# A change to a kernel

A Trainium2 kernel in raw Bass. Each change is traced through the code before it is run; then its result is given, and at the end why.

## The inputs

The reference program's inputs, by name, type and shape:

~~~text
x: float32 [32, 100, 256]
ctx_1024: float32 [32, 361, 256]
L0_xattn_Wq: float32 [256, 256]
L0_xattn_bq: float32 [256]
L0_xattn_Wkv: float32 [256, 512]
L0_xattn_bkv: float32 [512]
L0_ffn_centroids: float32 [8, 256]
L0_ffn_ln_g: float32 [8, 256]
L0_ffn_ln_b: float32 [8, 256]
L0_ffn_w1: float32 [8, 1024, 256]
L0_ffn_b1: float32 [8, 1024]
L0_ffn_w2: float32 [8, 256, 1024]
L0_ffn_b2: float32 [8, 256]
L1_xattn_Wq: float32 [256, 256]
L1_xattn_bq: float32 [256]
L1_xattn_Wk: float32 [256, 256]
L1_xattn_bk: float32 [256]
L1_xattn_Wv: float32 [256, 256]
L1_xattn_bv: float32 [256]
L1_xattn_Wo: float32 [256, 256]
L1_xattn_bo: float32 [256]
L1_xattn_g0: float32 [256]
L1_xattn_b0: float32 [256]
L1_xattn_g1: float32 [256]
L1_xattn_b1: float32 [256]
L1_ffn_Wg: float32 [8, 256]
L1_ffn_W1: float32 [8, 1024, 256]
L1_ffn_b1: float32 [8, 1024]
L1_ffn_Wo: float32 [256, 512]
L1_ffn_bo: float32 [256]
~~~

## The kernel

This version passes the check below. Parts that the changes do not touch are left out, as marked.

~~~python
from contextlib import ExitStack
import concourse.bass as bass
from concourse import mybir
ALU = mybir.AluOpType
ACT = mybir.ActivationFunctionType
F32 = mybir.dt.float32
BF16 = mybir.dt.bfloat16
F32R = mybir.dt.float32r
I32 = mybir.dt.int32
AX_X = mybir.AxisListType.X
NB, LQ, LK, D = 32, 100, 361, 256
DC = D // 128
LKP = LK + LK % 2
KTILES = [(0, 121), (121, 120), (241, 120)]
E = 8
F = 1024
FC = F // 128
GH = F // 2
TOK = NB * LQ
# ... lines 20 to 22 left out
NT0 = slot_tiles(TOK)
NT1 = slot_tiles(2 * TOK)
NTMAX = 64
class Batch:
    def __init__(self, r, p, low):
        self.r, self.p, self.low = r, p, low
# ... lines 29 to 51 left out
def stage_semaphore(nc, sems, name):
    sems.append(nc.alloc_semaphore(name=name))
    return sems[-1]
def end_stage(nc, sems):
    nc.clear_and_free_semaphores(sems)
    nc.all_engine_barrier()
class Links:
    def __init__(self, engine, sem):
        self.engine, self.sem, self.base, self.n = engine, sem, 0, 0
# ... lines 61 to 64 left out
def attention(nc, layer, t, env):
# ... lines 66 to 68 left out
    PER = DC * HT
# ... lines 70 to 72 left out
    NP = H // 2
# ... lines 74 to 77 left out
    X = env["X"]
# ... lines 79 to 83 left out
        rows, chunk, m = place(pos)
        return (chunk * 128 + rows.start) // HD + m
    POS = {head_at(pos): pos for pos in range(H)}
    sems = []
    with ExitStack() as ctx:
        def sb(name, shape, dt=F32):
            return ctx.enter_context(nc.sbuf_tensor(tag + name, shape, dt))
        def sem(name):
            return stage_semaphore(nc, sems, tag + name)
# ... lines 93 to 96 left out
        ident = sb("ident", [128, 128])
# ... lines 98 to 108 left out
        xT = sb("xT", [128, DC, LQ])
# ... lines 110 to 139 left out
        keep = sb("keep", [LQ, D])
        rows = sb("rows", [128, DC, E])
        if layer == 1:
            wo = sb("wo", [128, DC, D])
# ... lines 144 to 209 left out
        dve_turns = sem("dve_turns")
        pool_turns = env["pool_turns"]
# ... lines 212 to 220 left out
        gidx_ready = sem("gidx_ready")
        first = [(bq, t["bq"]), (bk, t["bk"]), (ident, t["ident"]), (wq, t["wq"]), (wv, t["wv"])]
# ... lines 223 to 231 left out
        block = ctx.enter_context(nc.Block())
        @block.sync
        def _(sp):
            def load(b):
                if b.low >= 2:
                    sp.wait_ge(cl_ready, b.count(1, -1))
                sp.dma_start(ct[b.p][:], t["ctx"][bass.ds(b.at, 1)].rearrange("o p c k -> p (o c) k")
                             ).then_inc(ct_loaded[b.p], 16)
# ... lines 240 to 270 left out
        def _(pe):
# ... lines 272 to 320 left out
            def score_rows(b, j):
# ... lines 322 to 325 left out
                for half in range(2):
                    rows, chunk, m = place(half * NP + j)
# ... lines 328 to 336 left out
            def scores(b, s):
# ... lines 338 to 346 left out
                for r in range(GROUPS):
                    rows = place(PER * r)[0]
                    nc.tensor.matmul(ST[0:n, r, 0:PER * LQ], ones_bf[rows, 0:n], MXM[rows, :, :, :],
                                     start=True, stop=False)
                for k, (K, Q) in enumerate(((KT[b.p], QM[b.p]), (KT[b.p], QL), (KL[b.p], QM[b.p]))):
                    for t in range(0, PER, HT):
                        for r in range(GROUPS):
                            rows, chunk, _ = place(PER * r + t)
# ... lines 355 to 367 left out
            def out_transposes(b, out, routed):
# ... lines 369 to 373 left out
                if routed:
                    src = keep if layer else xp
# ... lines 376 to 460 left out
        def _(act):
# ... lines 462 to 514 left out
            def projected(b):
# ... lines 516 to 518 left out
                for h in range(DC):
                    last = nc.scalar.activation(qf[:, h, :], M0[:, h * LQ:(h + 1) * LQ], ACT.Identity,
                                                bias=bq[:, h:h + 1])
# ... lines 522 to 596 left out
        def _(pool):
# ... lines 598 to 639 left out
            def gather(b):
                if b.low >= 2:
                    pool.wait_ge(x2_done, b.count(1, -1))
                wait_apart()
                nc.gpsimd.tensor_copy(gidx[b.p][:], env["slots"][:, bass.ds(b.at, 1)]).then_inc(gidx_ready, 1)
                pool.wait_ge(gidx_ready, b.count(1, 1))
                wait_apart()
                nc.gpsimd.indirect_dma_start(yg[b.p][:], None, t["ys"], bass.IndirectOffsetOnAxis(gidx[b.p][:], 0)
                                             ).then_inc(yg_loaded[b.p], 16)
# ... lines 649 to 663 left out
            def masked_low(b):
# ... lines 665 to 672 left out
                nc.gpsimd.tensor_tensor(
                    QL[:], qf[:].unsqueeze(2).to_broadcast([128, DC, HT, LQ]),
                    mask[:].unsqueeze(1).unsqueeze(3).to_broadcast([128, DC, HT, LQ]), ALU.mult).then_inc(ql_ready, 1)
            def masked_max(b):
# ... lines 677 to 679 left out
                nc.gpsimd.tensor_tensor(
                    MXM[:], mxT[:].unsqueeze(2).to_broadcast([128, DC, HT, LQ]),
                    mask_bf[:].unsqueeze(1).unsqueeze(3).to_broadcast([128, DC, HT, LQ]), ALU.mult).then_inc(mxm_ready, 1)
            def residual1(b):
                row = X[:, bass.ds(b.at, 1), :].rearrange("q o d -> q (o d)")
                pool.wait_ge(o3_ready, b.count(1, 1))
                nc.gpsimd.tensor_tensor(row, row, o3[:], ALU.add).then_inc(x3_ready, 1)
# ... lines 687 to 742 left out
        def _(dve):
            V_ = nc.vector
            link = Links(dve, dve_own[0])
            def wait_apart():
                dve.sem_inc(dve_turns, 1)
            def norm_stats(k, b, src):
# ... lines 749 to 754 left out
                V_.tensor_scalar(ve[k][:], mv[k][:, 1:2], LN_EPS, None, ALU.add).then_inc(var_ready[k], 1)
# ... lines 756 to 759 left out
            def input_stats(b):
                if layer == 1:
                    dve.wait_ge(yg_loaded[b.p], b.r * 16 + 16)
                    V_.scalar_tensor_tensor(xrow(b), yg[b.p][:], env["alpha"][:, bass.ds(b.at, 1)], xrow(b),
                                            ALU.mult, ALU.add).then_inc(x2_done, 1)
                    dve.wait_ge(x2_done, b.count(1, 1))
                norm_stats(0, b, xrow(b))
            def masked_queries(b):
# ... lines 768 to 770 left out
                V_.tensor_tensor(
                    QM[b.p][:], qf[:].unsqueeze(2).to_broadcast([128, DC, HT, LQ]),
                    mask[:].unsqueeze(1).unsqueeze(3).to_broadcast([128, DC, HT, LQ]), ALU.mult).then_inc(qm_ready, 1)
# ... lines 774 to 788 left out
            def normalise(b):
# ... lines 790 to 794 left out
                V_.tensor_tensor(o[:].rearrange("q (h d) -> q h d", h=H), mm[:, :, 0:HD],
                                 rs[:].unsqueeze(2).to_broadcast([LQ, H, HD]), ALU.mult).then_inc(norm_read, 1)
            def residual(b):
# ... lines 798 to 806 left out
                V_.tensor_tensor(o[:], o[:], qtok[b.p][:], ALU.add).then_inc(qtok_used, 1)
# ... lines 808 to 812 left out
            def shifted(out, k, shift):
                return V_.scalar_tensor_tensor(out, out, rstd[k][:], shift, ALU.mult, ALU.add)
# ... lines 815 to 818 left out
            def tail1c(b):
                rstd_of(1, b)
                shifted(o1[:], 1, b0b[:]).then_inc(o1_ready, 1)
# ... lines 822 to 837 left out
            def end1(b, part):
                if part == 0:
                    rstd_of(2, b)
                    shifted(o3[:], 2, b1b[:]).then_inc(o3_ready, 1)
# ... lines 842 to 901 left out
    end_stage(nc, sems)
# ... lines 903 to 908 left out
        link.sem, link.base, link.n = own[1], (i - LOOP_FROM // 2) * per, 0
# ... lines 910 to 912 left out
    link.sem, link.base, link.n = own[2], 0, 0
# ... lines 914 to 916 left out
def routing(nc, layer, t, env):
    NT = (NT0, NT1)[layer]
    tag = f"r{layer}_"
    BE = NB * E
    sems = []
    with ExitStack() as ctx:
        def sb(name, shape, dt=F32):
            return ctx.enter_context(nc.sbuf_tensor(tag + name, shape, dt))
        def sem(name):
            return stage_semaphore(nc, sems, tag + name)
        before = sb("before", [LQ, LQ])
# ... lines 928 to 948 left out
        tile_i = sb("tile_i", [LQ, NB], I32)
        row_i = sb("row_i", [LQ, NB], I32)
        row_no = sb("row_no", [LQ, 128])
        seq_no = sb("seq_no", [LQ, NB])
        tok_no = sb("tok_no", [LQ, 1])
        in_row = [sb(f"in_row{k}", [LQ, NB, 128], BF16) for k in range(layer + 1)]
# ... lines 955 to 960 stand in the diff
        loaded = sem("loaded")
        own = sem("own")
        act_ready = sem("act_ready")
        act_done = sem("act_done")
        mask_ready = sem("mask_ready")
        counted = sem("counted")
# ... lines 967 to 973 stand in the diff
        AFF = env["aff"]
        @block.sync
        def _(sp):
            for dst, src in consts:
# ... lines 978 to 989 stand in the diff
            if layer == 0:
                nc.scalar.activation(env["alpha"][:], top[:], ACT.Sigmoid).then_inc(act_done, 1)
            else:
                nc.scalar.activation(pr[:], w[:], ACT.Exp).then_inc(act_done, 1)
        @block.tensor
        def _(pe):
            pe.wait_ge(mask_ready, 1)
            nc.tensor.matmul(PS[0:LQ, 0, 0:BE], before[:], MM[:].rearrange("q b e -> q (b e)"),
                             start=True, stop=True)
            nc.tensor.matmul(PS[:, 1, 0:BE], ones[:], MM[:].rearrange("q b e -> q (b e)"),
                             start=True, stop=True).then_inc(counted, 1)
            for k in range(layer + 1):
                pe.wait_ge(slots_ready, k + 1)
                for b in range(NB):
                    last = nc.tensor.matmul(PS[:, 2, 0:3 * NT], in_row[k][:, b, :],
                                            in_tile[k][:, b].rearrange("q a j -> q (a j)"),
                                            start=(k == 0 and b == 0), stop=(k == layer and b == NB - 1))
            last.then_inc(listed, 1)
        @block.vector
        def _(dve):
# ... lines 1010 to 1021 left out
            dve.wait_ge(loaded, 16 * len(consts))
# ... lines 1023 to 1028 left out
            else:
# ... lines 1030 to 1041 left out
                V_.tensor_tensor(den[:], val[0][:], val[1][:], ALU.add).then_inc(mask_ready, 1)
# ... lines 1043 to 1045 left out
                for k in range(2):
                    V_.tensor_tensor(env["share"][k][:], val[k][:], den[:], ALU.mult).then_inc(share_ready, 1)
                dve.wait_ge(share_ready, 2)
# ... lines 1049 to 1062 left out
            link(V_.tensor_copy(env["tile_e"][:], fl[:]))
# ... lines 1064 to 1067 left out
            for k in range(layer + 1):
# ... lines 1069 to 1080 left out
                V_.tensor_tensor(in_tile[k][:, :, 0, :], in_tile[k][:, :, 2, :],
                                 seq_no[:].unsqueeze(2).to_broadcast([LQ, NB, NT]), ALU.mult)
                V_.tensor_scalar(in_tile[k][:, :, 1, :], in_tile[k][:, :, 2, :], tok_no[:], None, ALU.mult
                                 ).then_inc(slots_ready, 1)
                dve.wait_ge(slots_ready, k + 1)
            dve.wait_ge(listed, 1)
            link(V_.tensor_copy(seq_f[:], PS[:, 2, 0:NT]))
# ... lines 1088 to 1095 stand in the diff
            link(V_.tensor_copy(env["toks"][:, 0:NT], tok_f[:]))
# ... lines 1097 to 1111 stand in the diff
            return ctx.enter_context(nc.sbuf_tensor(tag + name, shape, dt))
        def sem(name):
# ... lines 1114 to 1138 stand in the diff
        PH = ctx.enter_context(nc.psum_tensor(tag + "PH", [128, 2, 512], F32))
        PT = ctx.enter_context(nc.psum_tensor(tag + "PT", [128, 2, 4, 128], F32))
        PY = ctx.enter_context(nc.psum_tensor(tag + "PY", [128, 512], F32))
        small_loaded = sem("small_loaded")
        turns = env["pool_turns"]
        idx_ready = sem("idx_ready")
        rows_loaded = sem("rows_loaded")
# ... lines 1146 to 1188 stand in the diff
            with sp.Fori(0, NT // 2) as i:
                for p in range(2):
                    store(i * 2 + p, p, i)
            if NT % 2:
                store(NT - 1, 0, NT // 2)
            sp.wait_ge(y_stored[0], 16 * ((NT + 1) // 2))
            sp.wait_ge(y_stored[1], 16 * (NT // 2))
        @block.gpsimd
        def _(pool):
            def gather(j, first):
                if not first:
                    pool.wait_ge(x_ps, j)
                pool.sem_inc(turns, 1)
                nc.gpsimd.tensor_copy(gidx[:], env["toks"][:, bass.ds(j, 1)]).then_inc(idx_ready, 1)
                pool.wait_ge(idx_ready, j + 1)
# ... lines 1204 to 1253 stand in the diff
        def _(pe):
            def rows(j, first):
                pe.wait_ge(rows_loaded, j * 16 + 16)
                if not first:
                    pe.wait_ge(xT_ready, j)
                for c in range(DC):
                    last = nc.tensor.transpose(PX[:, c * 128:(c + 1) * 128], xs[:, c * 128:(c + 1) * 128], ident[:])
                last.then_inc(x_ps, 1)
            def up(j, first):
# ... lines 1263 to 1269 stand in the diff
                        last = nc.tensor.matmul(PH[:, h, :], xT[:, c, :], rhs, start=(c == 0), stop=(c == DC - 1))
                last.then_inc(h_ps, 1)
            def turn(j, first):
# ... lines 1273 to 1315 stand in the diff
            pe.wait_ge(env["second_loaded"], SECOND)
            down(0, True)
            with pe.Fori(1, NT - 2) as j:
                turn(j, False)
                up(j + 1, False)
                rows(j + 2, False)
                down(j, False)
            turn(NT - 2, False)
            up(NT - 1, False)
            down(NT - 2, False)
            turn(NT - 1, False)
            down(NT - 1, False)
# ... lines 1328 to 1354 stand in the diff
                tile(j, False)
        @block.vector
# ... lines 1357 to 1374 stand in the diff
                dve.wait_ge(hT_ps, j + 1)
                if not first:
                    dve.wait_ge(y_ps, j)
                for g in range(4, G):
# ... lines 1379 to 1461 stand in the diff
            return ctx.enter_context(nc.sbuf_tensor(name, shape, dt))
        X = sb("X", [LQ, NB, D])
        affs = sb("affs", [LQ, NB, E])
        alpha = sb("alpha", [LQ, NB])
        share = [sb(f"share{k}", [LQ, NB]) for k in range(2)]
        slots = [sb(f"slots{k}", [LQ, NB], I32) for k in range(2)]
# ... lines 1468 to 1483 stand in the diff
            attention(nc, layer, {**consts, **io, **mine}, env)
            env["slots"] = slots
            mine = {n[3:]: a for n, a in t.items() if n.startswith(f"E{layer}_")}
            with ExitStack() as inner:
                if layer == 0:
                    second = inner.enter_context(nc.sbuf_tensor("w2", [128, E, FC, D], F32))
                    env["second"] = [(second[:, e], mine["w2"][:, e]) for e in range(E)]
                else:
                    second = inner.enter_context(nc.sbuf_tensor("b1_rows", [128, E, F], F32))
# ... lines 1493 to 1502 stand in the diff
    q = np.arange(LQ)
    rows = np.ones((128, 1), np.float32)
    return {
        "ident": np.eye(128, dtype=np.float32),
        "before": (q[:, None] < q[None, :]).astype(np.float32),
# ... lines 1508 to 1514 stand in the diff
        "A0_mask": (p[:, None] % ROWS // 16 == np.arange(ROWS // 16)[None, :]).astype(np.float32),
    }
def layouts(a):
    import numpy as np
    def chunks(w):
        return w.reshape(-1, 128, w.shape[-1]).transpose(1, 0, 2)
    def columns(v):
        return v.reshape(-1, 128).T
# ... lines 1523 to 1558 left out
~~~

## The check

Each version is built for the chip and then run in the instruction-level simulator with its race detector on. The run must end, and the outputs must be finite and agree with the reference within bounds. A version can fail by a data race, a semaphore race, a deadlock, NaN or inf, wrong values, a read of memory that it has not written, or a refusal by the build. The simulator fills memory that was never written with NaN and refuses most reads of bytes that still belong to an earlier tile. The race detector takes semaphore waits and drains, with what follows from them, as order. Queue order serves between TensorE's matmuls and transposes, except in the row-tile case below; on another engine it does not order a compute instruction's write after an earlier compute instruction's read, whatever the distance. It also counts as data races, when nothing orders them, two engines on one PSUM bank and 32-partition quadrant, reads included; two matmuls from different row tiles of one tiling mode into one bank and quadrant; and two Pool instructions in which different Q7 cores both read or both write the same 16 partitions, the cores being counted from each operand's start partition. A wait on an engine's compute instruction covers its earlier compute instructions. Most reads of SBUF or PSUM bytes last written under another tensor's name are refused, padding included.

## Change 1, to the kernel above

~~~diff
--- before.py
+++ after.py
@@ -955,6 +955,7 @@
         in_tile = [sb(f"in_tile{k}", [LQ, NB, 3, NT], BF16) for k in range(layer + 1)]
         tok_f = sb("tok_f", [128, NT])
         seq_f = sb("seq_f", [128, NT])
+        pair_f = sb("pair_f", [128, NT])
         second = sb("second_choice", [128, NT])
         spare = sb("spare", [128, 1])
         PS = ctx.enter_context(nc.psum_tensor(tag + "PS", [128, 3, 512], F32))
@@ -967,7 +968,6 @@
         slots_ready = sem("slots_ready")
         listed = sem("listed")
         share_ready = sem("share_ready")
-        shares_stored = sem("shares_stored")
         consts = [(before, t["before"]), (pref, t["pref"]), (starts, t["starts"]), (tile_no, t["tile_no"]),
                   (row_no, t["row_no"]), (seq_no, t["seq_no"]), (tok_no, t["tok_no"]), (spare, t["spare"])]
         block = ctx.enter_context(nc.Block())
@@ -978,12 +978,6 @@
                 sp.dma_start(dst[:], src).then_inc(loaded, 16)
             for dst, src in env["second"]:
                 sp.dma_start(dst, src).then_inc(env["second_loaded"], 16)
-            if layer == 1:
-                sp.wait_ge(share_ready, 2)
-                for k in range(2):
-                    sp.dma_start(t["shares"][k * TOK:(k + 1) * TOK, :].rearrange("(q b) o -> q (b o)", q=LQ),
-                                 env["share"][k][:]).then_inc(shares_stored, 16)
-                sp.wait_ge(shares_stored, 32)
         @block.scalar
         def _(act):
             act.wait_ge(act_ready, 1)
@@ -1088,8 +1082,7 @@
             if layer == 1:
                 link(V_.tensor_scalar(second[:], seq_f[:], float(NB), None, ALU.is_ge))
                 link(V_.scalar_tensor_tensor(tok_f[:], PS[:, 2, NT:2 * NT], float(NB), seq_f[:], ALU.mult, ALU.add))
-                link(V_.scalar_tensor_tensor(env["pairs"][:, 0:NT], second[:], float(TOK - NB), tok_f[:],
-                                             ALU.mult, ALU.add))
+                link(V_.scalar_tensor_tensor(pair_f[:], second[:], float(TOK - NB), tok_f[:], ALU.mult, ALU.add))
                 link(V_.scalar_tensor_tensor(seq_f[:], second[:], float(-NB), seq_f[:], ALU.mult, ALU.add))
             link(V_.tensor_copy(tok_f[:], PS[:, 2, NT:2 * NT]))
             link(V_.scalar_tensor_tensor(tok_f[:], seq_f[:], float(LQ), tok_f[:], ALU.mult, ALU.add))
@@ -1097,15 +1090,15 @@
             if layer == 1:
                 link(V_.tensor_scalar(seq_f[:], PS[:, 2, 2 * NT:3 * NT], -1.0, 1.0, ALU.mult, ALU.add))
                 link(V_.tensor_scalar(seq_f[:], seq_f[:], spare[:], None, ALU.mult))
-                link(V_.tensor_tensor(env["rows_to"][:, 0:NT], seq_f[:], tok_f[:], ALU.add))
+                link(V_.tensor_tensor(env["pairs"][:, 0:NT], seq_f[:], pair_f[:], ALU.add))
             if layer == 0:
                 dve.wait_ge(act_done, 1)
     end_stage(nc, sems)
-def expert_tiles(nc, layer, t, env):
-    NT = (NT0, NT1)[layer]
-    G = FC if layer == 0 else FC // 2
+def expert_tiles(nc, t, env):
+    NT = NT0
+    G = FC
     SECOND = 16 * len(env["second"])
-    tag = f"e{layer}_"
+    tag = "e0_"
     sems = []
     with ExitStack() as ctx:
         def sb(name, shape, dt=F32):
@@ -1114,25 +1107,15 @@
             return stage_semaphore(nc, sems, tag + name)
         w1 = env["w1"]
         ident = sb("ident", [128, 128])
-        if layer == 0:
-            w2 = env["second_buf"]
-            lng = sb("lng", [128, E * DC])
-            lnb = sb("lnb", [128, E * DC])
-            b1 = sb("b1", [128, E * FC])
-            b2 = sb("b2", [128, E, D])
-        else:
-            wo = sb("wo", [128, G, D])
-            b1 = env["second_buf"]
-            b2 = sb("b2", [128, D])
-            sidx = [sb(f"sidx{p}", [128, 1], I32) for p in range(2)]
-            ridx = sb("ridx", [128, 1], I32)
-            share = [sb(f"share{p}", [128, 1]) for p in range(2)]
-            ab = sb("ab", [128, F])
-            sg = sb("sg", [128, GH])
+        w2 = env["second_buf"]
+        lng = sb("lng", [128, E * DC])
+        lnb = sb("lnb", [128, E * DC])
+        b1 = sb("b1", [128, E * FC])
+        b2 = sb("b2", [128, E, D])
         gidx = sb("gidx", [128, 1], I32)
         xs = sb("xs", [128, D])
         xT = sb("xT", [128, DC, 128])
-        hs = sb("hs", [128, F if layer == 0 else GH])
+        hs = sb("hs", [128, F])
         hT = sb("hT", [128, G, 128])
         y = [sb(f"y{p}", [128, D]) for p in range(2)]
         PX = ctx.enter_context(nc.psum_tensor(tag + "PX", [128, 512], F32))
@@ -1146,43 +1129,20 @@
         x_ps = sem("x_ps")
         xT_ready = sem("xT_ready")
         h_ps = sem("h_ps")
-        h_read = sem("h_read")
-        sig_in = sem("sig_in")
-        sig_done = sem("sig_done")
         h_ready = sem("h_ready")
         hT_ps = sem("hT_ps")
         hT_act = sem("hT_act")
         hT_dve = sem("hT_dve")
         y_ps = sem("y_ps")
         y_ready = sem("y_ready")
-        y_sum = sem("y_sum")
-        sums_started = sem("sums_started")
-        out_stored = sem("out_stored")
-        sidx_ready = sem("sidx_ready")
-        ridx_ready = sem("ridx_ready")
-        share_loaded = [sem(f"share_loaded{p}") for p in range(2)]
         y_stored = [sem(f"y_stored{p}") for p in range(2)]
-        small = [(ident, t["ident"])]
-        if layer == 0:
-            small += [(lng, t["lng"]), (lnb, t["lnb"]), (b1, t["b1"]), (b2, t["b2"].partition_broadcast(128))]
-        else:
-            small += [(wo, t["wo"]), (b2, t["b2"].partition_broadcast(128))]
+        small = [(ident, t["ident"]), (lng, t["lng"]), (lnb, t["lnb"]), (b1, t["b1"]),
+                 (b2, t["b2"].partition_broadcast(128))]
         block = ctx.enter_context(nc.Block())
         @block.sync
         def _(sp):
             for dst, src in small:
                 sp.dma_start(dst[:], src).then_inc(small_loaded, 16)
-            if layer == 1:
-                sp.dma_start(t["sums"][0:TOK, :].rearrange("(b q) d -> q b d", q=LQ), env["X"][:]
-                             ).then_inc(sums_started, 16)
-                sp.dma_start(t["sums"][TOK:TOK + 128, :], t["keep"][0:128, :]).then_inc(sums_started, 16)
-                sp.wait_ge(y_stored[0], 16 * ((NT + 1) // 2))
-                sp.wait_ge(y_stored[1], 16 * (NT // 2))
-                for i in range(2):
-                    half = slice(i * TOK // 2, (i + 1) * TOK // 2)
-                    sp.dma_start(t["out_rows"][half, :], t["sums"][half, :]).then_inc(out_stored, 16)
-                sp.wait_ge(out_stored, 32)
-                return
             def store(j, p, r):
                 sp.wait_ge(y_ready, j + 1)
                 sp.dma_start(t["ys"][bass.ds(j * 128, 128), :], y[p][:]).then_inc(y_stored[p], 16)
@@ -1204,50 +1164,9 @@
                 pool.sem_inc(turns, 1)
                 nc.gpsimd.indirect_dma_start(xs[:], None, t["keep"], bass.IndirectOffsetOnAxis(gidx[:], 0)
                                              ).then_inc(rows_loaded, 16)
-            def gather_shares(j, p, low):
-                if low >= 2:
-                    pool.wait_ge(y_ready, j - 1)
-                pool.sem_inc(turns, 1)
-                nc.gpsimd.tensor_copy(sidx[p][:], env["pairs"][:, bass.ds(j, 1)]).then_inc(sidx_ready, 1)
-                pool.wait_ge(sidx_ready, j + 1)
-                pool.sem_inc(turns, 1)
-                nc.gpsimd.indirect_dma_start(share[p][:], None, t["shares"], bass.IndirectOffsetOnAxis(sidx[p][:], 0)
-                                             ).then_inc(share_loaded[p], 16)
-            def add_rows(j, p, r, low):
-                pool.wait_ge(y_ready, j + 1)
-                if low == 0:
-                    pool.wait_ge(sums_started, 32)
-                else:
-                    pool.wait_ge(y_stored[1 - p], r * 16 + 16 * p)
-                pool.sem_inc(turns, 1)
-                nc.gpsimd.tensor_copy(ridx[:], env["rows_to"][:, bass.ds(j, 1)]).then_inc(ridx_ready, 1)
-                pool.wait_ge(ridx_ready, j + 1)
-                pool.sem_inc(turns, 1)
-                nc.gpsimd.indirect_dma_start(t["sums"], bass.IndirectOffsetOnAxis(ridx[:], 0), y[p][:], None,
-                                             compute_op=ALU.add).then_inc(y_stored[p], 16)
             gather(0, True)
-            if layer == 0:
-                with pool.Fori(1, NT) as j:
-                    gather(j, False)
-            else:
-                gather(1, False)
-                for j in range(2, 6):
-                    gather(j, False)
-                    gather_shares(j - 2, j % 2, j - 2)
-                    if j >= 4:
-                        add_rows(j - 4, j % 2, 0, j - 4)
-                with pool.Fori(3, NT // 2) as i:
-                    for p in range(2):
-                        gather(i * 2 + p, False)
-                        gather_shares(i * 2 + (p - 2), p, 2)
-                        add_rows(i * 2 + (p - 4), p, i - 2, 1)
-                for j in range(NT // 2 * 2, NT + 2):
-                    if j < NT:
-                        gather(j, False)
-                    gather_shares(j - 2, j % 2, 2)
-                    add_rows(j - 4, j % 2, j // 2 - 2, 1)
-                for j in range(NT - 2, NT):
-                    add_rows(j, j % 2, j // 2, 1)
+            with pool.Fori(1, NT) as j:
+                gather(j, False)
         def expert_of(engine, j):
             return engine.value_load(env["tile_e"][0:1, bass.ds(j, 1)], min_val=0, max_val=E - 1)
         @block.tensor
@@ -1263,7 +1182,7 @@
                 e = expert_of(pe, j)
                 pe.wait_ge(xT_ready, j + 1)
                 if not first:
-                    pe.wait_ge(h_ready if layer == 0 else h_read, j)
+                    pe.wait_ge(h_ready, j)
                 for h in range(2):
                     for c in range(DC):
                         rhs = w1[:, bass.ds(e, 1), c, h * 512:(h + 1) * 512].rearrange("p o f -> p (o f)")
@@ -1273,43 +1192,24 @@
                 pe.wait_ge(h_ready, j + 1)
                 if not first:
                     pe.wait_ge(hT_act, j)
-                    if layer == 0:
-                        pe.wait_ge(hT_dve, j)
+                    pe.wait_ge(hT_dve, j)
                 for g in range(G):
                     last = nc.tensor.transpose(PT[:, g // 4, g % 4, :], hs[:, g * 128:(g + 1) * 128], ident[:])
                 last.then_inc(hT_ps, 1)
             def down(j, first):
-                if layer == 0:
-                    e = expert_of(pe, j)
+                e = expert_of(pe, j)
                 pe.wait_ge(hT_act, j + 1)
-                if layer == 0:
-                    pe.wait_ge(hT_dve, j + 1)
+                pe.wait_ge(hT_dve, j + 1)
                 if not first:
-                    pe.wait_ge(y_sum if layer else y_ready, j)
+                    pe.wait_ge(y_ready, j)
                 for g in range(G):
-                    rhs = wo[:, g, :] if layer else w2[:, bass.ds(e, 1), g, :].rearrange("p o f -> p (o f)")
+                    rhs = w2[:, bass.ds(e, 1), g, :].rearrange("p o f -> p (o f)")
                     last = nc.tensor.matmul(PY[:, 0:D], hT[:, g, :], rhs, start=(g == 0), stop=(g == G - 1))
                 last.then_inc(y_ps, 1)
             pe.wait_ge(small_loaded, 16 * len(small))
             rows(0, True)
             up(0, True)
             rows(1, False)
-            if layer == 1:
-                up(1, False)
-                turn(0, True)
-                rows(2, False)
-                with pe.Fori(2, NT - 1) as j:
-                    up(j, False)
-                    turn(j - 1, False)
-                    rows(j + 1, False)
-                    down(j - 2, False)
-                up(NT - 1, False)
-                turn(NT - 2, False)
-                down(NT - 3, False)
-                turn(NT - 1, False)
-                down(NT - 2, False)
-                down(NT - 1, False)
-                return
             turn(0, True)
             up(1, False)
             rows(2, False)
@@ -1328,27 +1228,19 @@
         @block.scalar
         def _(act):
             def tile(j, first):
-                if layer == 0:
-                    act.wait_ge(h_ps, j + 1)
-                    if not first:
-                        act.wait_ge(hT_ps, j)
-                    nc.scalar.activation(hs[:, 0:512], PH[:, 0, :], ACT.Copy)
-                    nc.scalar.activation(hs[:, 512:F], PH[:, 1, :], ACT.Copy).then_inc(h_ready, 1)
-                    e = expert_of(act, j)
-                    act.wait_ge(hT_ps, j + 1)
-                    if not first:
-                        act.wait_ge(y_ps, j)
-                    for g in range(4):
-                        a = nc.scalar.activation(hT[:, g, :], PT[:, 0, g, :], ACT.Relu,
-                                                 bias=b1[:, bass.ds(e * FC + g, 1)])
-                    a.then_inc(hT_act, 1)
-                else:
-                    act.wait_ge(sig_in, j + 1)
-                    nc.scalar.activation(sg[:], ab[:, GH:F], ACT.Sigmoid).then_inc(sig_done, 1)
-                    act.wait_ge(hT_ps, j + 1)
-                    if not first:
-                        act.wait_ge(y_ps, j)
-                    nc.scalar.activation(hT[:], PT[:, 0], ACT.Copy).then_inc(hT_act, 1)
+                act.wait_ge(h_ps, j + 1)
+                if not first:
+                    act.wait_ge(hT_ps, j)
+                nc.scalar.activation(hs[:, 0:512], PH[:, 0, :], ACT.Copy)
+                nc.scalar.activation(hs[:, 512:F], PH[:, 1, :], ACT.Copy).then_inc(h_ready, 1)
+                e = expert_of(act, j)
+                act.wait_ge(hT_ps, j + 1)
+                if not first:
+                    act.wait_ge(y_ps, j)
+                for g in range(4):
+                    a = nc.scalar.activation(hT[:, g, :], PT[:, 0, g, :], ACT.Relu,
+                                             bias=b1[:, bass.ds(e * FC + g, 1)])
+                a.then_inc(hT_act, 1)
             act.wait_ge(small_loaded, 16 * len(small))
             tile(0, True)
             with act.Fori(1, NT) as j:
@@ -1357,18 +1249,14 @@
         def _(dve):
             V_ = nc.vector
             def columns(j, first):
-                if layer == 0:
-                    e = expert_of(dve, j)
+                e = expert_of(dve, j)
                 dve.wait_ge(x_ps, j + 1)
                 if not first:
                     dve.wait_ge(h_ps, j)
-                if layer == 0:
-                    for c in range(DC):
-                        a = V_.tensor_scalar(xT[:, c, :], PX[:, c * 128:(c + 1) * 128],
-                                             lng[:, bass.ds(e * DC + c, 1)], lnb[:, bass.ds(e * DC + c, 1)],
-                                             ALU.mult, ALU.add)
-                else:
-                    a = V_.tensor_copy(xT[:].rearrange("p c q -> p (c q)"), PX[:, 0:D])
+                for c in range(DC):
+                    a = V_.tensor_scalar(xT[:, c, :], PX[:, c * 128:(c + 1) * 128],
+                                         lng[:, bass.ds(e * DC + c, 1)], lnb[:, bass.ds(e * DC + c, 1)],
+                                         ALU.mult, ALU.add)
                 a.then_inc(xT_ready, 1)
             def hidden(j, first):
                 e = expert_of(dve, j)
@@ -1379,83 +1267,296 @@
                     a = V_.tensor_scalar(hT[:, g, :], PT[:, 1, g - 4, :], b1[:, bass.ds(e * FC + g, 1)], 0.0,
                                          ALU.add, ALU.max)
                 a.then_inc(hT_dve, 1)
-            def biased(j, first):
+            def finish(j, p, r, low):
                 e = expert_of(dve, j)
+                dve.wait_ge(y_ps, j + 1)
+                if low >= 2:
+                    dve.wait_ge(y_stored[p], r * 16)
+                row = b2[:, bass.ds(e, 1), :].rearrange("p o f -> p (o f)")
+                V_.tensor_tensor(y[p][:], PY[:, 0:D], row, ALU.add).then_inc(y_ready, 1)
+            dve.wait_ge(small_loaded, 16 * len(small))
+            columns(0, True)
+            columns(1, False)
+            hidden(0, True)
+            columns(2, False)
+            finish(0, 0, 0, 0)
+            hidden(1, False)
+            columns(3, False)
+            finish(1, 1, 0, 1)
+            with dve.Fori(1, (NT - 2) // 2) as i:
+                for p in range(2):
+                    j = i * 2 + p
+                    hidden(j, False)
+                    columns(j + 2, False)
+                    finish(j, p, i, 2)
+            for j in range(NT - 2 - NT % 2, NT):
+                hidden(j, False)
+                if j + 2 < NT:
+                    columns(j + 2, False)
+                finish(j, j % 2, j // 2, 2)
+    end_stage(nc, sems)
+def gated_tiles(nc, t, env):
+    NT = NT1
+    G = GH // 128
+    ROUND = 4
+    ROUNDS = NB // ROUND
+    tag = "g1_"
+    sems = []
+    with ExitStack() as ctx:
+        def sb(name, shape, dt=F32):
+            return ctx.enter_context(nc.sbuf_tensor(tag + name, shape, dt))
+        def sem(name):
+            return stage_semaphore(nc, sems, tag + name)
+        w1, b1, X = env["w1"], env["second_buf"], env["X"]
+        ident = sb("ident", [128, 128])
+        wo = sb("wo", [128, G, D])
+        b2 = sb("b2", [LQ, D])
+        ssum = sb("ssum", [LQ, NB])
+        gidx = [sb(f"gidx{p}", [128, 1], I32) for p in range(2)]
+        sidx = [sb(f"sidx{p}", [128, 1], I32) for p in range(2)]
+        xs = [sb(f"xs{p}", [128, D]) for p in range(2)]
+        xT = [sb(f"xT{p}", [128, DC, 128]) for p in range(2)]
+        ab = sb("ab", [128, F])
+        sg = sb("sg", [128, GH])
+        hs = [sb(f"hs{p}", [128, GH]) for p in range(2)]
+        GR = [sb(f"GR{p}", [LQ, 2, ROUND, GH]) for p in range(2)]
+        part = sb("part", [LQ, GH])
+        comb = [sb(f"comb{p}", [LQ, GH]) for p in range(2)]
+        gT = [sb(f"gT{p}", [128, G, LQ]) for p in range(2)]
+        y = [sb(f"y{p}", [LQ, D]) for p in range(2)]
+        PX = ctx.enter_context(nc.psum_tensor(tag + "PX", [128, 512], F32))
+        PH = ctx.enter_context(nc.psum_tensor(tag + "PH", [128, 2, 2, 512], F32))
+        PT = ctx.enter_context(nc.psum_tensor(tag + "PT", [128, 512], F32))
+        PY = ctx.enter_context(nc.psum_tensor(tag + "PY", [128, 2, 512], F32))
+        small_loaded = sem("small_loaded")
+        turns = env["pool_turns"]
+        gidx_ready = sem("gidx_ready")
+        sidx_ready = sem("sidx_ready")
+        rows_loaded = [sem(f"rows_loaded{p}") for p in range(2)]
+        x_ps = sem("x_ps")
+        xT_ready = sem("xT_ready")
+        h_ps = sem("h_ps")
+        sig_in = sem("sig_in")
+        h_read = sem("h_read")
+        sig_done = sem("sig_done")
+        h_ready = sem("h_ready")
+        g_stored = [sem(f"g_stored{p}") for p in range(2)]
+        ssum_ready = sem("ssum_ready")
+        g_loaded = [sem(f"g_loaded{p}") for p in range(2)]
+        part_ready = sem("part_ready")
+        comb_ready = sem("comb_ready")
+        gT_ps = sem("gT_ps")
+        gT_sb = sem("gT_sb")
+        y_ps = sem("y_ps")
+        y_ready = sem("y_ready")
+        y_stored = [sem(f"y_stored{p}") for p in range(2)]
+        dve_turns = sem("dve_turns")
+        small = [(ident, t["ident"]), (wo, t["wo"]), (b2, t["b2"].partition_broadcast(LQ))]
+        SMALL = 16 * len(small)
+        block = ctx.enter_context(nc.Block())
+        def expert_of(engine, j):
+            return engine.value_load(env["tile_e"][0:1, bass.ds(j, 1)], min_val=0, max_val=E - 1)
+        @block.sync
+        def _(sp):
+            def load(r):
+                if r == 0:
+                    sp.wait_ge(g_stored[0], 16 * ((NT + 1) // 2))
+                    sp.wait_ge(g_stored[1], 16 * (NT // 2))
+                if r >= 2:
+                    sp.wait_ge(comb_ready, ROUND * (r - 1))
+                for k in range(2):
+                    rows = t["gated"][k * TOK:(k + 1) * TOK, :].rearrange("(q b) f -> q b f", b=NB)
+                    sp.dma_start(GR[r % 2][:, k], rows[:, ROUND * r:ROUND * (r + 1), :]).then_inc(g_loaded[r % 2], 16)
+            for dst, src in small:
+                sp.dma_start(dst[:], src).then_inc(small_loaded, 16)
+            load(0)
+            load(1)
+            for b in range(NB):
+                sp.wait_ge(y_ready, b + 1)
+                sp.dma_start(t["out_rows"][b * LQ:(b + 1) * LQ, :], y[b % 2][:]).then_inc(y_stored[b % 2], 16)
+                if b % ROUND == ROUND - 1 and b // ROUND + 2 < ROUNDS:
+                    load(b // ROUND + 2)
+            for p in range(2):
+                sp.wait_ge(y_stored[p], 16 * (NB // 2))
+        @block.gpsimd
+        def _(pool):
+            def gather(j, p, first):
+                if not first:
+                    pool.wait_ge(x_ps, j - 1)
+                pool.sem_inc(turns, 1)
+                nc.gpsimd.tensor_copy(gidx[p][:], env["toks"][:, bass.ds(j, 1)]).then_inc(gidx_ready, 1)
+                pool.wait_ge(gidx_ready, j + 1)
+                pool.sem_inc(turns, 1)
+                nc.gpsimd.indirect_dma_start(xs[p][:], None, t["keep"], bass.IndirectOffsetOnAxis(gidx[p][:], 0)
+                                             ).then_inc(rows_loaded[p], 16)
+            def scatter(j, p, r, first):
+                pool.wait_ge(h_ready, j + 1)
+                if not first:
+                    pool.wait_ge(g_stored[p], r * 16)
+                pool.sem_inc(turns, 1)
+                nc.gpsimd.tensor_copy(sidx[p][:], env["pairs"][:, bass.ds(j, 1)]).then_inc(sidx_ready, 1)
+                pool.wait_ge(sidx_ready, j + 1)
+                pool.sem_inc(turns, 1)
+                nc.gpsimd.indirect_dma_start(t["gated"], bass.IndirectOffsetOnAxis(sidx[p][:], 0), hs[p][:], None
+                                             ).then_inc(g_stored[p], 16)
+            gather(0, 0, True)
+            gather(1, 1, True)
+            for j in (2, 3):
+                gather(j, j % 2, False)
+                scatter(j - 2, j % 2, 0, True)
+            with pool.Fori(2, (NT - 1) // 2) as i:
+                for p in range(2):
+                    gather(i * 2 + p, p, False)
+                    scatter(i * 2 + (p - 2), p, i - 1, False)
+            for j in range((NT - 1) // 2 * 2, NT + 2):
+                if j < NT:
+                    gather(j, j % 2, False)
+                scatter(j - 2, j % 2, (j - 2) // 2, False)
+        @block.tensor
+        def _(pe):
+            def rows(j, p, r, first):
+                pe.wait_ge(rows_loaded[p], r * 16 + 16)
+                if not first:
+                    pe.wait_ge(xT_ready, j)
+                for c in range(DC):
+                    last = nc.tensor.transpose(PX[:, c * 128:(c + 1) * 128], xs[p][:, c * 128:(c + 1) * 128], ident[:])
+                last.then_inc(x_ps, 1)
+            def up(j, p, low):
+                e = expert_of(pe, j)
+                pe.wait_ge(xT_ready, j + 1)
+                if low >= 2:
+                    pe.wait_ge(h_read, j - 1)
+                for h in (1, 0):
+                    for c in range(DC):
+                        rhs = w1[:, bass.ds(e, 1), c, h * 512:(h + 1) * 512].rearrange("p o f -> p (o f)")
+                        last = nc.tensor.matmul(PH[:, p, h, :], xT[p][:, c, :], rhs, start=(c == 0), stop=(c == DC - 1))
+                last.then_inc(h_ps, 1)
+            pe.wait_ge(small_loaded, SMALL)
+            rows(0, 0, 0, True)
+            for j in range(2):
+                rows(j + 1, (j + 1) % 2, (j + 1) // 2, False)
+                up(j, j, j)
+            with pe.Fori(1, (NT - 1) // 2) as i:
+                for p in range(2):
+                    rows(i * 2 + (p + 1), 1 - p, i + p, False)
+                    up(i * 2 + p, p, 2)
+            for j in range((NT - 1) // 2 * 2, NT):
+                if j + 1 < NT:
+                    rows(j + 1, (j + 1) % 2, (j + 1) // 2, False)
+                up(j, j % 2, 2)
+            def turn(b):
+                pe.wait_ge(comb_ready, b + 1)
+                if b >= 1:
+                    pe.wait_ge(gT_sb, b)
+                for g in range(G):
+                    last = nc.tensor.transpose(PT[:, g * LQ:(g + 1) * LQ], comb[b % 2][:, g * 128:(g + 1) * 128],
+                                               ident[0:LQ, 0:LQ])
+                last.then_inc(gT_ps, 1)
+            def down(b):
+                pe.wait_ge(gT_sb, b + 1)
+                if b >= 2:
+                    pe.wait_ge(y_ready, b - 1)
+                for g in range(G):
+                    last = nc.tensor.matmul(PY[0:LQ, b % 2, 0:D], gT[b % 2][:, g, :], wo[:, g, :],
+                                            start=(g == 0), stop=(g == G - 1))
+                last.then_inc(y_ps, 1)
+            turn(0)
+            for b in range(NB):
+                if b + 1 < NB:
+                    turn(b + 1)
+                down(b)
+        @block.scalar
+        def _(act):
+            def sigmoid(j, first):
+                act.wait_ge(sig_in, j + 1)
+                if not first:
+                    act.wait_ge(h_ready, j)
+                nc.scalar.activation(sg[:], ab[:, GH:F], ACT.Sigmoid).then_inc(sig_done, 1)
+            sigmoid(0, True)
+            with act.Fori(1, NT) as j:
+                sigmoid(j, False)
+            for b in range(NB):
+                act.wait_ge(gT_ps, b + 1)
+                if b >= 2:
+                    act.wait_ge(y_ps, b - 1)
+                nc.scalar.activation(gT[b % 2][:].rearrange("p g q -> p (g q)"), PT[:, 0:G * LQ], ACT.Copy
+                                     ).then_inc(gT_sb, 1)
+        @block.vector
+        def _(dve):
+            V_ = nc.vector
+            def columns(j, p, first):
+                dve.wait_ge(x_ps, j + 1)
+                if not first:
+                    dve.wait_ge(h_ps, j - 1)
+                V_.tensor_copy(xT[p][:].rearrange("p c q -> p (c q)"), PX[:, 0:D]).then_inc(xT_ready, 1)
+            def biased(j, p, first):
+                e = expert_of(dve, j)
+                bias = b1[:, bass.ds(e, 1), :].rearrange("p o f -> p (o f)")
                 dve.wait_ge(h_ps, j + 1)
-                bias = b1[:, bass.ds(e, 1), :].rearrange("p o f -> p (o f)")
                 if not first:
                     dve.wait_ge(h_ready, j)
-                V_.tensor_tensor(ab[:, GH:F], PH[:, 1, :], bias[:, GH:F], ALU.add).then_inc(sig_in, 1)
-                V_.tensor_tensor(ab[:, 0:GH], PH[:, 0, :], bias[:, 0:GH], ALU.add).then_inc(h_read, 1)
-            def gated(j, first):
+                V_.tensor_tensor(ab[:, GH:F], PH[:, p, 1, :], bias[:, GH:F], ALU.add).then_inc(sig_in, 1)
+                V_.tensor_tensor(ab[:, 0:GH], PH[:, p, 0, :], bias[:, 0:GH], ALU.add).then_inc(h_read, 1)
+            def gated(j, p, r, first):
                 dve.wait_ge(h_read, j + 1)
                 dve.wait_ge(sig_done, j + 1)
                 if not first:
-                    dve.wait_ge(hT_ps, j)
-                V_.tensor_tensor(hs[:], ab[:, 0:GH], sg[:], ALU.mult).then_inc(h_ready, 1)
-            def finish(j, p, r, low):
-                if layer == 0:
-                    e = expert_of(dve, j)
-                dve.wait_ge(y_ps, j + 1)
-                if low >= 2:
-                    dve.wait_ge(y_stored[p], r * 16)
-                row = b2[:, bass.ds(e, 1), :].rearrange("p o f -> p (o f)") if layer == 0 else b2[:]
-                if layer == 0:
-                    V_.tensor_tensor(y[p][:], PY[:, 0:D], row, ALU.add).then_inc(y_ready, 1)
-                else:
-                    V_.tensor_tensor(y[p][:], PY[:, 0:D], row, ALU.add).then_inc(y_sum, 1)
-                    dve.wait_ge(y_sum, j + 1)
-                    dve.wait_ge(share_loaded[p], r * 16 + 16)
-                    V_.tensor_scalar(y[p][:], y[p][:], share[p][:], None, ALU.mult).then_inc(y_ready, 1)
-            dve.wait_ge(small_loaded, 16 * len(small))
-            if layer == 1:
-                dve.wait_ge(env["second_loaded"], SECOND)
-            columns(0, True)
-            columns(1, False)
-            if layer == 0:
-                hidden(0, True)
-                columns(2, False)
-                finish(0, 0, 0, 0)
-                hidden(1, False)
-                columns(3, False)
-                finish(1, 1, 0, 1)
-                with dve.Fori(1, (NT - 2) // 2) as i:
-                    for p in range(2):
-                        j = i * 2 + p
-                        hidden(j, False)
-                        columns(j + 2, False)
-                        finish(j, p, i, 2)
-                for j in range(NT - 2 - NT % 2, NT):
-                    hidden(j, False)
-                    if j + 2 < NT:
-                        columns(j + 2, False)
-                    finish(j, j % 2, j // 2, 2)
-            else:
-                def tile(j, first, last):
-                    biased(j, first)
-                    if not last:
-                        columns(j + 1, False)
-                    gated(j, first)
-                biased(0, True)
-                gated(0, True)
-                tile(1, False, False)
-                for j in (2, 3):
-                    tile(j, False, False)
-                    finish(j - 2, j % 2, 0, j - 2)
-                with dve.Fori(2, (NT - 1) // 2) as i:
-                    for p in range(2):
-                        tile(i * 2 + p, False, False)
-                        finish(i * 2 + (p - 2), p, i - 1, 2)
-                for j in range((NT - 1) // 2 * 2, NT):
-                    tile(j, False, j == NT - 1)
-                    finish(j - 2, j % 2, j // 2 - 1, 2)
-                for j in range(NT - 2, NT):
-                    finish(j, j % 2, j // 2, 2)
+                    dve.wait_ge(g_stored[p], r * 16)
+                V_.tensor_tensor(hs[p][:], ab[:, 0:GH], sg[:], ALU.mult).then_inc(h_ready, 1)
+            def shifted(b):
+                row = X[:, bass.ds(b, 1), :].rearrange("q o d -> q (o d)")
+                dve.sem_inc(dve_turns, 1)
+                V_.scalar_tensor_tensor(row, b2[:], ssum[:, bass.ds(b, 1)], row, ALU.mult, ALU.add)
+            def tile(j, p, r, low, last, b):
+                biased(j, p, low == 0)
+                if not last:
+                    columns(j + 2, p, False)
+                gated(j, p, r, low < 2)
+                if b is not None:
+                    shifted(b)
+            V_.tensor_tensor(ssum[:], env["share"][0][:], env["share"][1][:], ALU.add).then_inc(ssum_ready, 1)
+            dve.wait_ge(small_loaded, SMALL)
+            dve.wait_ge(env["second_loaded"], 16 * len(env["second"]))
+            dve.wait_ge(ssum_ready, 1)
+            columns(0, 0, True)
+            columns(1, 1, True)
+            for j in range(2):
+                tile(j, j, 0, j, False, j)
+            with dve.Fori(1, NB // 2) as i:
+                for p in range(2):
+                    tile(i * 2 + p, p, i, 2, False, i * 2 + p)
+            with dve.Fori(NB // 2, (NT - 2) // 2) as i:
+                for p in range(2):
+                    tile(i * 2 + p, p, i, 2, False, None)
+            for j in range((NT - 2) // 2 * 2, NT):
+                tile(j, j % 2, j // 2, 2, j + 2 >= NT, None)
+            def combine(b):
+                r, k = b // ROUND, b % ROUND
+                dve.wait_ge(g_loaded[r % 2], 32 * (r // 2 + 1))
+                if b >= 1:
+                    dve.wait_ge(comb_ready, b)
+                V_.tensor_scalar(part[:], GR[r % 2][:, 1, k, :], env["share"][1][:, b:b + 1], None, ALU.mult
+                                 ).then_inc(part_ready, 1)
+                dve.wait_ge(part_ready, b + 1)
+                if b >= 2:
+                    dve.wait_ge(gT_ps, b - 1)
+                V_.scalar_tensor_tensor(comb[b % 2][:], GR[r % 2][:, 0, k, :], env["share"][0][:, b:b + 1], part[:],
+                                        ALU.mult, ALU.add).then_inc(comb_ready, 1)
+            def total(b):
+                dve.wait_ge(y_ps, b + 1)
+                if b >= 2:
+                    dve.wait_ge(y_stored[b % 2], 16 * (b // 2))
+                V_.tensor_tensor(y[b % 2][:], PY[0:LQ, b % 2, 0:D], X[:, b, :], ALU.add).then_inc(y_ready, 1)
+            combine(0)
+            combine(1)
+            for b in range(NB):
+                total(b)
+                if b + 2 < NB:
+                    combine(b + 2)
     end_stage(nc, sems)
 def program(nc, t):
     t["keep"] = nc.dram_tensor("keep_rows", (TOK, D), F32, kind="Internal").ap()
-    t["shares"] = nc.dram_tensor("token_shares", (2 * TOK, 1), F32, kind="Internal").ap()
-    t["sums"] = nc.dram_tensor("sums", (TOK + 128, D), F32, kind="Internal").ap()
+    t["gated"] = nc.dram_tensor("gated_rows", (2 * TOK + 128, GH), F32, kind="Internal").ap()
     t["out_rows"] = t["out"].rearrange("b q d -> (b q) d")
     with ExitStack() as ctx:
         def sb(name, shape, dt=F32):
@@ -1468,16 +1569,14 @@
         toks = sb("toks", [128, NTMAX], I32)
         tile_e = sb("tile_e", [128, NTMAX], I32)
         pairs = sb("pairs", [128, NTMAX], I32)
-        rows_to = sb("rows_to", [128, NTMAX], I32)
         pool_turns = ctx.enter_context(nc.semaphore("pool_turns"))
         env = {"pool_turns": pool_turns, "X": X, "aff": affs, "alpha": alpha, "share": share,
                "slots": slots, "toks": toks, "tile_e": tile_e,
-               "pairs": pairs, "rows_to": rows_to}
+               "pairs": pairs}
         env["w1"] = sb("w1", [128, E, DC, F])
         consts = {n: t[n] for n in ("ident", "before", "pref", "starts", "tile_no", "row_no", "seq_no", "tok_no", "spare")}
         for layer in range(2):
-            NT = (NT0, NT1)[layer]
-            ys = nc.dram_tensor(f"tile_rows{layer}", (NT * 128, D), F32, kind="Internal").ap()
+            ys = nc.dram_tensor("tile_rows", (NT0 * 128, D), F32, kind="Internal").ap() if layer == 0 else None
             mine = {n[3:]: a for n, a in t.items() if n.startswith(f"A{layer}_")}
             io = {"x": t["x"], "ctx": t["ctx"], "keep": t["keep"], "ys": t.get("ys"), "w1": t[f"E{layer}_w1"]}
             env["slots"] = slots[0]
@@ -1493,10 +1592,13 @@
                     env["second"] = [(second[:], mine["b1"].partition_broadcast(128))]
                 env["second_buf"] = second
                 env["second_loaded"] = inner.enter_context(nc.semaphore(f"second_loaded{layer}"))
-                shared = {n: t[n] for n in ("keep", "shares", "sums", "out_rows")}
+                shared = {n: t[n] for n in ("keep", "gated", "out_rows")}
                 routing(nc, layer, {**consts, **shared}, env)
-                expert_tiles(nc, layer, {**consts, **shared, "ys": ys, **mine}, env)
-            t["ys"] = ys
+                if layer == 0:
+                    expert_tiles(nc, {**consts, **shared, "ys": ys, **mine}, env)
+                    t["ys"] = ys
+                else:
+                    gated_tiles(nc, {**consts, **shared, **mine}, env)
 def constants():
     import numpy as np
     p = np.arange(128)
@@ -1508,7 +1610,7 @@
         "pref": rows * (E - np.arange(E, dtype=np.float32)),
         "starts": rows * (128 * np.arange(NTMAX, dtype=np.float32)),
         "tile_no": rows * np.arange(NTMAX, dtype=np.float32),
-        "spare": (TOK + p[:, None]).astype(np.float32),
+        "spare": (2 * TOK + p[:, None]).astype(np.float32),
         "row_no": rows[0:LQ] * np.arange(128, dtype=np.float32),
         "seq_no": rows[0:LQ] * np.arange(NB, dtype=np.float32),
         "tok_no": q[:, None].astype(np.float32),
~~~

### Trace

1. Hunks in order.
- Routing gains `pair_f`; `shares_stored` and the SP store of the shares go.
- `env["pairs"]` becomes `pair_f` plus the spare term; `rows_to` goes.
- `expert_tiles` loses every layer-1 branch, buffer and semaphore.
- New `gated_tiles`: double `xs`, `xT`, `hs`, `GR`, `comb`, `gT`, `y`; single `ab`, `sg`, `part`; PSUM PX, PH, PT, PY; in-place `shifted` on X.
- `program`: DRAM `gated_rows` (2·TOK+128, 512) replaces `shares` and `sums`; `spare` becomes 2·TOK+p.

2. Routing and layer 0. `pair_f` is written by a linked instruction and read by a later linked one. The body of `link` is left out. With seq' = b+32k, pairs = q·32 + b + 32k + k·(3200−32) = k·3200 + q·32 + b, which matches `"(q b) f -> q b f", b=NB` over `k*TOK`. Empty slots go to 6400+p, unique per partition and below 6528. Removed wait `sp.wait_ge(share_ready, 2)`: `dve.wait_ge(share_ready, 2)` remains, before `end_stage`. The layer-0 path keeps its waits line for line; removed semaphores served layer 1 only.

3. Space. PSUM: 1+4+1+2 = 8 banks, exactly full. SBUF per partition: w1 65536, b1_rows 32768, X 32768, persistent small about 2500; ident 512, wo 4096, b2 1024, xs 2048, xT 2048, ab 4096, sg 2048, hs 4096, GR 32768, part 2048, comb 4096, gT 3200, y 2048. About 197,800 bytes against roughly 212,992: it fits.

4. Tile phase, NT. `slot_tiles` is left out; NT1 is at least 50 (6400/128) and at most `NTMAX` 64. Take 57. PE: rows(0), rows(1), up(0), rows(2), up(1), loop i=1..27 gives rows 3..56, up 2..55, tail up(56). `rows(j)` waits `rows_loaded[p] >= 16·(j//2)+16`; for j=3, p=1, r=1, value 32, met by gathers 1 and 3. DVE: tiles 0,1, then 2..31, 32..53, tail 54..56 with `last` from 55. Pool: gathers to 56, scatters to 56. All counts agree.

5. Buffers of the tile phase.
- PX: `rows(j)` waits `xT_ready >= j`, the copy of tile j−1.
- `xT[p]`: `columns(j)` waits `h_ps >= j-1`, up(j−2).
- PH[p]: `up(j)` waits `h_read >= j-1`; that increment covers both DVE reads of tile j−2.
- `xs[p]`, `gidx[p]`: `x_ps >= j-1` follows `rows_loaded[p]` of gather j−2.
- `ab`: `biased` waits `h_ready >= j`, which follows `sig_done`.
- `sg`: `act.wait_ge(h_ready, j)`.
- `hs[p]`, `sidx[p]`: `g_stored[p] >= r*16`; scatter j waits `h_ready >= j+1`, after that DVE wait, so no later increment meets it.

6. Cycle in the tile phase? DVE tile j needs rows(j+2), which needs gather(j+2). Pool issues gather(j+2) after scatter(j−1), which waits `h_ready >= j`, given in tile j−1. PE issues rows(j+2) after up(j), waiting `xT_ready >= j+2` from tile j−1. Every wait points backwards.

7. Scatters into `gated`. Scatter j writes `t["gated"]` rows from `sidx[p]` and waits only `g_stored[p] >= r*16`, that is scatter j−2. Is scatter 1 ordered after scatter 0? Pool lines between them: `x_ps >= 2`, `gidx_ready`, `h_ready >= 2`, `sidx_ready`. `gated(1, 1, 0, True)` has no `g_stored` wait. In general `h_ready >= j+1` carries `g_stored[p]` for j−2; `gated` has no wait on `g_stored[1-p]` for j−1. The removed `add_rows` held exactly this wait: `pool.wait_ge(y_stored[1 - p], r * 16 + 16 * p)`.

8. Do neighbouring scatters share bytes? Filled slots map to distinct rows. An empty slot in partition p of any tile writes row 6400+p. NT·128 − 6400 slots are empty (896 for NT=57). `starts` at multiples of 128 and one expert per tile put gaps at the end of each expert's last tile, in high partitions, and any tiles past the last used one are wholly empty. The last expert's partly filled tile and an empty tile after it, or two trailing empty tiles, both write row 6527 and its neighbours. With eight experts padded and a tile count sized for the worst case, trailing empty tiles are likely, though this depends on the data and on `slot_tiles`. The Trainium skill, "DMA: Bandwidth & Descriptors", states that one queue does not order two DMAs and that only the completion semaphore does. Two in-flight writes to the same spare rows are unordered: a write-write race in DRAM, harmless to values.

9. `shifted`. It reads `ssum` after `ssum_ready` and `b2` after `small_loaded`; it writes X row b with no increment. `total(b)` reads it after `combine` waits `part_ready` and `comb_ready`, DVE increments later than every `shifted`, which cover earlier DVE instructions. The row read and written in place is fully aligned.

10. Token phase. `load(0)` waits both `g_stored` totals, 16·29 and 16·28. `load(r)` waits `comb_ready >= 4(r-1)`, the last reader of `GR[r%2]`. `combine` waits `g_loaded >= 32·(r//2+1)`; load r+2 is held until round r is consumed, so 32 is met only by both loads. `part`: `comb_ready >= b`. `comb[b%2]`: `gT_ps >= b-1`. PT: `gT_sb >= b`. `gT`: `y_ps >= b-1`. PY half: `y_ready >= b-1`. `y`: `y_stored >= 16·(b//2)`.

11. Cycle in the token phase? load(2) is issued after the store of b=3, which waits total(3); it waits `comb_ready >= 4`, reached by combine(3) after total(1). combine(8) follows total(6), after load(2). PE down(b) follows turn(b+1), needing combine(b+1), issued after total(b−1). That chain closes. Transposes of [100,128] land at columns g·100, 400 of 512, one bank; `total` has one PSUM input.

12. Values. out = X + (s0+s1)·b2 + (s0·g0 + s1·g1)·wo equals the old sum of s_k·(g_k·wo + b2). All 6400 rows are written once before loading, if every pair owns a slot. Swapping h to (1, 0) touches separate banks.

13. Weighing. Counts, space, cycles and values close. The open fault is steps 7 and 8: consecutive scatters of opposite parity lack the cross-parity wait that the removed code had, and they share the spare rows whenever neighbouring tiles have empty slots in the same partitions, most plausibly at the tail. It would be met before the token phase. It depends on the routing data, so a pass remains possible, but a data race on `gated_rows` is the expected result.

Verdict before the run: it fails with a data race (chance of passing: 33 in 100).

### Result

The version failed with a data race.

~~~text
RaceCondition: Single-core race (core 0)
WRITE(gated_rows) without proper synchronization with prior op WRITE(gated_rows) that updates g1_g_stored0 to 448, but this WRITE only waited on g1_g_stored0 >= 432 since its last clear or decrement (320 increments before that are not counted). Both are SDMA packets (numbered per (queue, engine) ring, over the whole run, in the order their producers registered them): prior is packet #175 on SWDGE queue 0 (qPoolDynamic) engine 0; current is packet #176 on SWDGE queue 0 (qPoolDynamic) engine 0: same ring (engine 0), but no packet from #175 up to (not including) #176 carries DMB or WB, and a bit  [cut]
Prior Instruction I-10493 :  PL DMACopy out=[dt.float32@gated_rows_set:[[512, 6528], [1, 512]]] in=[dt.float32@g1_hs0_set:[[512, 128], [1, 512]], dt.int32@g1_sidx0_set:[[1, 128], [1, 1]], R[Pool_last_index_10491]] queue=qPoolDynamic mode=Copy oob_is_err=True cce_op=AluOpType.bypass single_packet=False ant_dge_precooked=False  update:S[g1_g_stored0]+=16
Current Instruction I-10502 :  PL DMACopy out=[dt.float32@gated_rows_set:[[512, 6528], [1, 512]]] in=[dt.float32@g1_hs1_set:[[512, 128], [1, 512]], dt.int32@g1_sidx1_set:[[1, 128], [1, 1]], R[Pool_last_index_10500]] queue=qPoolDynamic mode=Copy oob_is_err=True cce_op=AluOpType.bypass single_packet=False ant_dge_precooked=False  update:S[g1_g_stored1]+=16
~~~

## Trying a fix

Steps 7 and 8 found it. `g1_g_stored0` at 448 is the 28th even scatter, j=54; scatter 55 knows only 432, from the `h_ready` chain. Queue order leaves the two `gated_rows` writes free. Each scatter needs its predecessor's completion, `16 * (r + p)` on `g_stored[1 - p]`. The message is cut after "a bit".

~~~diff
--- before.py
+++ after.py
@@ -1394,4 +1394,6 @@
                 if not first:
                     pool.wait_ge(g_stored[p], r * 16)
+                if p or not first:
+                    pool.wait_ge(g_stored[1 - p], r * 16 + 16 * p)
                 pool.sem_inc(turns, 1)
                 nc.gpsimd.tensor_copy(sidx[p][:], env["pairs"][:, bass.ds(j, 1)]).then_inc(sidx_ready, 1)
~~~

For odd j the predecessor is even scatter r, count 16·(r+1); for even j it is odd scatter r−1, count 16·r. Scatter 0 has no predecessor and skips the wait; scatter 1 takes it. All writes to `gated_rows` then form one chain. The awaited DMA is always issued earlier by Pool, so no cycle arises, and later increments follow the wait. Space is unchanged. The remaining risk is a fault in the token phase that the first one hid. Chance of passing: 88 in 100.

The patched version passed the check.

The pass confirms that a wait on the previous scatter's semaphore cures the fault for the check; the patched version was not run on a chip. It does not show which rows collided. The count 432 does not come from the `h_ready` chain alone: Pool's own wait `pool.wait_ge(g_stored[p], r * 16)` in scatter 54 asks for the same count. The pass gives up the overlap of the last neighbouring scatters. The older `pool.wait_ge(g_stored[p], r * 16)` stays, though the previous scatter's new wait already covers it. No other place to mend shows in the printed code.

## Why change 1 failed

The rule that decides the case comes from the Trainium skill, "DMA: Bandwidth & Descriptors": one engine and queue do not order the writes of two DMAs, and the completion semaphore does. Before the change, `add_rows` was protected by its wait on `y_stored[1 - p]`. The shared rows are likely the spare rows that `2 * TOK + p` names. If only these collide, a chip is unharmed, because `load` reads rows below 6400 only (not run).

On a chip. If only the spare rows collide, only the checker objects to this; by the code and the pages no harm to the result on a chip then follows (not run).

The trace in hindsight. Step 7 decided it by finding the lost cross-parity wait; step 8 supplied the likely shared rows. Step 4 took NT = 57 because `slot_tiles` is left out; the message shows only that tile 55 exists, so NT is at least 56, and the totals in step 10 rest on that figure. Step 2 rested on the unprinted `link`, step 8 on the routing data. The result settles the doubt of step 13 for the check: two neighbouring scatters do collide, and late. The pass of the patched version, which touches only `scatter`, agrees with steps 3, 5, 6 and 9 to 12 in the simulator.

To carry over. When an indirect scatter is rewritten, check whether two scatters can address the same destination rows, such as shared spare rows for empty slots. If so, the later one must be ordered after the full completion of the earlier one, or the two must be given separate rows. With two source buffers in turn, a wait that only frees the source buffer does not order the destination after the scatter from the other buffer.
